# A change to a kernel

A Trainium2 kernel in raw Bass. Each change is traced through the code before it is run; then its result is given, and at the end why.

## The inputs

From the reference program:

~~~python
kernel_name = 'mk_gnn_resnorm_d4_gnn_r8_2c6a7d'
~~~

The reference program's inputs, by name, type and shape:

~~~text
x: float32 [12500, 32]
src: int32 [400000]
dst: int32 [400000]
edge_attr_2: float32 [400000, 2]
edge_attr_3: float32 [400000, 3]
edge_attr_5: float32 [400000, 5]
edge_weight: float32 [400000]
edge_weight1: float32 [400000, 1]
L0_gnn_W: float32 [6, 8, 8]
L1_gnn_weight: float32 [4, 4, 32, 32]
L2_gnn_g: float32 [32, 96]
L2_gnn_mu: float32 [3, 2]
L2_gnn_sigma: float32 [3, 2]
L2_gnn_root: float32 [32, 32]
L2_gnn_bias: float32 [32]
L3_gnn_w1: float32 [1, 64]
L3_gnn_b1: float32 [64]
L3_gnn_w2: float32 [64, 384]
L3_gnn_b2: float32 [384]
~~~

## The kernel

This version passes the check below. Parts that the changes do not touch are left out, as marked.

~~~python
import concourse.bass as bass
from concourse import mybir
from contextlib import ExitStack
import math
F32 = mybir.dt.float32
I32 = mybir.dt.int32
U32 = mybir.dt.uint32
BF16 = mybir.dt.bfloat16
ALU = mybir.AluOpType
ACT = mybir.ActivationFunctionType
AX = mybir.AxisListType
N, E = 12500, 400000
P = 128
TP = E // P
NP, NJ = 125, 100
T = 25
# ... lines 17 to 45 left out
class Count:
    def __init__(self, h):
        self.h, self.n, self.i, self.per, self.first = h, 0, None, 0, 0
# ... lines 49 to 51 left out
    def now(self):
        return self.n if self.i is None else self.i * self.per + self.n
    def enter(self, i, per):
        self.i, self.per, self.first = i, per, self.n
# ... lines 56 to 58 left out
def gnn_kernel(nc, x, src, dst, ea2, ea3, ea5, ew, ew1, W0, W1, G2, MU, SG, ROOT, BIAS, w1, b1, w2, b2, out):
    ctx = ExitStack()
    with ctx:
# ... lines 62 to 67 left out
        def sem(name):
            if name not in sems:
                sems[name] = ctx.enter_context(nc.semaphore("m_" + name))
            return sems[name]
        scan_d = dram("scan", [E, 32])
        T0_d = dram("t0", [N, 128])
        X1_d = dram("x1", [N, 32])
        inj_d = dram("inj", [E + N, 32])
        T2_d = dram("t2", [N, 96])
        T3_d = dram("t3", [N, 32])
        pay_d = dram("pay", [P * NT1, 33])
# ... lines 79 to 88 left out
        endi = sb("endi", [P, NJ], U32)
        endb = sb("endb", [P, 32], U32)
        cross = sb("cross", [P, 4])
        begi = sb("begi", [P, NJ], U32)
        d0i = sb("d0i", [P, 1], I32)
# ... lines 94 to 102 left out
        fe = sb("fe", [P, 1], U32)
        tails = sb("tails", [P, 32])
        frow = sb("frow", [P, 32])
# ... lines 106 to 135 left out
        def barrier(e, name):
            n = barriers[name] = barriers.get(name, 0) + 1
            e.drain().then_inc(sem("bar"), 1)
            e.wait_ge(sem("bar"), 5 * n)
            e.sem_inc(idle2 if name == "sync" else idle, 1)
        def held(e):
            e.sem_inc(idle, 1)
        PARTS = ((0, 24), (24, 24), (48, 24), (72, 28))
# ... lines 144 to 148 left out
        bj = lambda a: a[0:NP, :].unsqueeze(2).to_broadcast([NP, NJ, 32])
# ... lines 150 to 167 left out
        bidx = cv(NJ, U32)
# ... lines 169 to 180 left out
        iob = iop.unsqueeze(1).to_broadcast([P, 5, 125])
# ... lines 182 to 198 left out
        S1 = Spread()
        S1.inj = [cv(32 * T) for _ in range(4)]
        S1.at = [cv(2 * T) for _ in range(4)]
        S1.si = [cv(32 * (T + 1)) for _ in range(2)]
        S1.so = [cv(32 * (T + 1)) for _ in range(2)]
        S1.siv = [a.rearrange("p (f t) -> p f t", f=32) for a in S1.si]
        S1.sov = [a.rearrange("p (f t) -> p f t", f=32) for a in S1.so]
        S1.xb = cv(128 * T)
        S1.xT = [cv(512) for _ in range(2)]
        S1.yw = [cv(512) for _ in range(2)]
        S1.tent = cv(8 * T)
        S1.tu = cv(4 * T)
        S1.pay = [cv(33 * T) for _ in range(4)]
        S1.adr = [cv(T, U32) for _ in range(4)]
        S1.pq, S1.pi, S1.pa = cv(T), cv(T, I32), cv(T)
        S1.wt, S1.wl = cv(128), cv(128)
        assert cv.at <= TOP
        S1.tv = ps[7][:, 0:4 * T]
        S1.cen = ps[7][:, 200:204]
        S1.mr = psall[:, 2048:2048 + 32 * (T + 1)]
        S1.mrv = S1.mr.rearrange("p (f t) -> p f t", f=32)
        QUADS = [(4 * g, 4) for g in range(6)] + [(24, 1)]
# ... lines 221 to 234 left out
        for layer in range(3):
# ... lines 236 to 243 left out
            L.idx = [cv(T, U32) for _ in range(3)]
# ... lines 245 to 250 left out
            L.siv = [a.rearrange("p (f t) -> p f t", f=32) for a in L.si]
            L.sov = [a.rearrange("p (f t) -> p f t", f=32) for a in L.so]
            L.mrv = L.mr.rearrange("p (f t) -> p f t", f=32)
            L.sit = [a[:, :, 1:T + 1].rearrange("p f t -> p t f") for a in L.siv]
# ... lines 255 to 280 left out
        L3.idx = [cv(T, U32) for _ in range(4)]
# ... lines 282 to 298 left out
        GROUPS = [(5 * (g // 2) + 3 * (g % 2), 3 - g % 2) for g in range(10)]
# ... lines 300 to 305 left out
        def b3(a, n):
            return a.unsqueeze(3).to_broadcast([P, a.shape[1], a.shape[2], n])
        def bm2(a, n):
            return a.unsqueeze(2).to_broadcast([P, a.shape[1], n, a.shape[2]])
# ... lines 310 to 334 left out
        def vector_setup(e):
# ... lines 336 to 349 left out
            e.tensor_copy(fe[:, :], fef[:, :]).then_inc(dv.up(), 1)
# ... lines 351 to 361 left out
            e.tensor_tensor(ohh, hhi.unsqueeze(2).to_broadcast([P, C5, 125]), io125[:, :].unsqueeze(1).to_broadcast([P, C5, 125]), ALU.is_equal).then_inc(dv.up(), 1)
            e.tensor_tensor(ohl, hlo.unsqueeze(2).to_broadcast([P, C5, NJ]), io125[:, 0:NJ].unsqueeze(1).to_broadcast([P, C5, NJ]), ALU.is_equal).then_inc(dv.up(), 1)
# ... lines 364 to 384 left out
        def vector_ends(e):
            e.tensor_copy(nid[0:NP], nidi[0:NP, :]).then_inc(dv.up(), 1)
            e.memset(bcf, float(2 * E)).then_inc(dv.up(), 1)
            e.memset(icf, float(2 * E)).then_inc(dv.up(), 1)
# ... lines 389 to 411 left out
            e.tensor_scalar(bcf[0:NP], cnt[0:NP, :], 0.0, float(2 * E), ALU.is_equal, ALU.mult).then_inc(dv.up(), 1)
# ... lines 413 to 419 left out
            e.scalar_tensor_tensor(out=icf[0:NP], in0=icf[0:NP], scalar=float(E), in1=junk[0:NP, 0:NJ], op0=ALU.add, op1=ALU.mult).then_inc(dv.up(), 1)
# ... lines 421 to 458 left out
        def onehot(e, n, sl):
            return e.tensor_tensor(O[sl], h5[:, :, bass.ds(n, 1)].to_broadcast([P, 5, 125]), iob, ALU.is_equal)
        def vector_starts(e):
# ... lines 462 to 489 left out
            for b in range(0, 125, 25):
                after(e)
                e.tensor_tensor(
                    big.rearrange("p (t b) -> p t b", t=27), cum[0:NP, b:b + 25].unsqueeze(1).to_broadcast([NP, 27, 25]),
                    tid[0:NP].unsqueeze(2).to_broadcast([NP, 27, 25]), ALU.is_le).then_inc(dv.up(), 1)
# ... lines 495 to 504 left out
            e.tensor_scalar(lst[0:NP, 1:2], ps[6][0:NP, 1:2], 0.0, float(5 * E), ALU.is_equal, ALU.mult).then_inc(dv.up(), 1)
# ... lines 506 to 518 left out
            e.memset(var[:, 0:32], float(5 * E)).then_inc(dv.up(), 1)
# ... lines 520 to 530 left out
        def vector_chunk1(e, c, i, k):
            s4, s2 = k % 4, k % 2
# ... lines 533 to 543 left out
            pq, pi, pa, ai = S1.pq, S1.pi, S1.pa, S1.adr[s4].bitcast(I32)
            pay = S1.pay[s4].rearrange("p (t c) -> p t c", c=33)
            def outer(t0, t1, name):
                up(e.tensor_tensor(xb[:, t0:t1], so_[:, t0:t1].unsqueeze(2).to_broadcast([P, t1 - t0, 4, 32]),
                                   tv[:, t0:t1].unsqueeze(3).to_broadcast([P, t1 - t0, 4, 32]), ALU.mult), name)
# ... lines 549 to 551 left out
            def rank(q):
# ... lines 553 to 556 left out
                up(e.tensor_reduce(pq[:, 5 * q:5 * q + 5].unsqueeze(2), tm, AX.X, ALU.add))
            def mix(g):
                t0, n = QUADS[g]
# ... lines 560 to 563 left out
                up(e.tensor_tensor(w.rearrange("p (t o a) -> p t o a", t=n, a=4), y,
                                   tu[:, t0:t0 + n].unsqueeze(2).to_broadcast([P, n, 32, 4]), ALU.mult), f"mx{g}")
                prev()
                up(e.tensor_reduce(pay[:, t0:t0 + n, 0:32], w.rearrange("p (t o a) -> p t o a", t=n, a=4), AX.X, ALU.add))
            e.wait_ge(sem(f"at1_{s4}"), nth4(0 if i is None else i, k) * 16)
            e.wait_ge(sem("p1_b"), c * 2 + 2)
            up(e.tensor_tensor(S1.tent.rearrange("p (q m) -> p q m", m=4), S1.at[s4].unsqueeze(2).to_broadcast([P, 2 * T, 4]),
                               S1.cen.unsqueeze(1).to_broadcast([P, 2 * T, 4]), ALU.subtract), "tent")
            up(e.tensor_copy(S1.siv[s2][:, :, 0:1], S1.sov[1 - s2][:, :, T:T + 1]))
# ... lines 573 to 585 left out
            e.wait_ge(sem(f"sc{s4}"), (0 if i is None else i * 400) + (416 if k == 4 else 16))
# ... lines 587 to 608 left out
            up(e.tensor_copy(S1.adr[s4], pa), "adr")
# ... lines 610 to 629 left out
        def vector_rows2(e, c, i, k, b):
# ... lines 631 to 633 left out
            e.tensor_tensor(F1.OHv[b], numbers2(k, b).to_broadcast([P, 4, 5, NJ]),
                            iop[:, 0:NJ].unsqueeze(1).unsqueeze(1).to_broadcast([P, 4, 5, NJ]), ALU.is_equal).then_inc(dv.up(), 1)
# ... lines 636 to 647 left out
        def vector_chunk2(e, c, i, k):
            i_ = 0 if i is None else i
            vector_rows2(e, c, i_, k, 0)
            if i is None:
# ... lines 652 to 673 left out
        def vector_root(e, b):
            j0, nj = PARTS[b]
            to, fr = (a[0:NP, 32 * j0:32 * (j0 + nj)].rearrange("p (j c) -> p j c", c=32) for a in (xr, xs))
            after(e)
            e.tensor_tensor(to, fr, biasg[0:NP, :].unsqueeze(1).to_broadcast([NP, nj, 32]), ALU.add).then_inc(dv.up(), 1)
        def vector_table2(e, b):
            j0, nj = PARTS[b]
# ... lines 681 to 775 left out
        def vector_layer2(e, L, i, k):
# ... lines 777 to 783 left out
            e.tensor_tensor(DV, bm2(a2, 3), mug[:, :].rearrange("p (k d) -> p k d", k=3).unsqueeze(1).to_broadcast([P, T, 3, 2]), ALU.subtract).then_inc(dv.up(), 1)
# ... lines 785 to 787 left out
            e.tensor_tensor(DF, DF, sgg[:, :].unsqueeze(1).to_broadcast([P, T, 6]), ALU.mult).then_inc(dv.up(), 1)
# ... lines 789 to 800 left out
        ORDER = ("mA0 mB0 mA1 mB1 bk0 mA2 mB2 r1 bk1 mA3 mB3 bk2 mA4 mB4 r3 mA5 mB5 r4 al0 mA6 mB6 r5 sc al1 "
# ... lines 802 to 804 left out
        BACK3 = ("bk0", "bk1", "bk2", "sc")
        def v3(c, name):
            return c * PER3 + (mk["base3"] + AT3[name])
        def along3(e, k, j):
            f_ = L3.gb[k % 4][:, :, 8:32].rearrange("p t (j v) -> p t j v", j=3)
            return e.tensor_tensor(L3.gp[j].rearrange("p (t c v) -> p t c v", t=T, c=3), f_[:, :, j].unsqueeze(2).to_broadcast([P, T, 3, 8]),
                                   frp[k % 2][:, :, :, j:j + 1].to_broadcast([P, T, 3, 8]), ALU.mult)
        def back3(e, k, q):
            Sv = L3.sums[k % 2][:, :, 8:32].rearrange("p t (c u) -> p t c u", c=3)
            return e.tensor_tensor(L3.bp[q].rearrange("p (t u o) -> p t u o", t=T, u=8), Sv[:, :, q].unsqueeze(3).to_broadcast([P, T, 8, 3]),
                                   frp[k % 2][:, :, q].unsqueeze(2).to_broadcast([P, T, 8, 3]), ALU.mult)
        def vector_chunk3(e, c, i, k, first=False, last=False):
# ... lines 817 to 825 left out
            def mul(g):
                t0, n = GROUPS[g]
# ... lines 828 to 832 left out
                if g in ONPE:
                    m = 3 * ONPE.index(g)
                    e.tensor_tensor(
                        L3.prodA[:, m:m + 3], Rg[:, :, 0:256].rearrange("p t (v b) -> p t v b", v=16),
                        L3.G[s2][:, t0:t0 + n].unsqueeze(3).to_broadcast([P, n, 16, 16]), ALU.mult).then_inc(dv.up(), 1)
                    e.tensor_tensor(
                        L3.prodE[:, 2 * m:2 * m + 6], Rg[:, :, 256:384].unsqueeze(2).to_broadcast([P, n, 2, 128]),
                        L3.GE[s2][:, t0:t0 + n].rearrange("p t a v -> p (t a) v").unsqueeze(3).to_broadcast([P, 2 * n, 16, 8]), ALU.mult).then_inc(dv.up(), 1)
# ... lines 841 to 844 left out
                e.tensor_tensor(
                    pr[:, :, 0:256].rearrange("p t (b v) -> p t b v", v=16), Rg[:, :, 0:256].rearrange("p t (b v) -> p t b v", v=16),
                    L3.G[s2][:, t0:t0 + n].unsqueeze(2).to_broadcast([P, n, 16, 16]), ALU.mult).then_inc(dv.up(), 1)
                e.tensor_tensor(
                    pr[:, :, 256:512], Rg[:, :, 256:384].unsqueeze(2).to_broadcast([P, n, 2, 128]),
                    L3.GE[s2][:, t0:t0 + n].rearrange("p t a v -> p (t a) v").unsqueeze(2).to_broadcast([P, 2 * n, 8, 16]), ALU.mult).then_inc(dv.up(), 1)
            def red(g):
                t0, n = GROUPS[g]
# ... lines 853 to 855 left out
                e.tensor_reduce(L3.sums[s2][:, t0:t0 + n].rearrange("p t c -> p (t c)"),
# ... lines 857 to 886 left out
            back("sc")
# ... lines 888 to 896 left out
        def vector_back3(e, c, k, name):
# ... lines 898 to 904 left out
            else:
                e.wait_ge(dv.h, v3(c - 1, "sc"))
# ... lines 907 to 917 left out
        def vector_edges3(e):
# ... lines 919 to 940 left out
            dv.n = v3(125, "sc")
        vector_body = {0: vector_layer0, 2: vector_layer2}
        DV_CHUNK = {0: 27, 2: 25}
        def vector_edges(e, layer):
# ... lines 945 to 950 left out
            with e.Fori(0, IT) as i:
                dv.enter(i, per)
                for k in range(BODY):
# ... lines 954 to 957 left out
                    e.tensor_copy(L.siv[s2][:, :, 0:1], prev[:, :, T:T + 1]).then_inc(dv.up(), 1)
# ... lines 959 to 965 left out
        def vector_ends_of(e, layer):
            barrier(e, "vector")
            if layer != 1:
                so_ = L3.so[0] if layer == 3 else layers[layer].sov[(BODY - 1) % 2]
                e.tensor_copy(tails[:, :].unsqueeze(2), so_[:, :, T:T + 1]).then_inc(dv.up(), 1)
# ... lines 971 to 973 left out
                e.wait_ge(sem(f"frow{layer}"), 16)
                e.tensor_tensor(frow[:, :], frow[:, :], ps[7][:, 0:32], ALU.add).then_inc(dv.up(), 1)
                mk[layer, "frow"] = dv.n
# ... lines 977 to 980 left out
            else:
                e.memset(agg[0:NP, :], 0.0).then_inc(dv.up(), 1)
                mk[layer, "frow"] = dv.n
# ... lines 984 to 1000 left out
        def vector_norm(e, layer, b):
            j0, nj = PARTS[b]
# ... lines 1003 to 1005 left out
            each = lambda a: a.unsqueeze(2).to_broadcast([NP, nj, 32])
# ... lines 1007 to 1017 left out
            after(e)
            e.tensor_scalar(M, M, 1.0 / 32, None, ALU.mult).then_inc(dv.up(), 1)
            after(e)
            e.tensor_tensor(X3, X3, each(M), ALU.subtract).then_inc(dv.up(), 1)
            after(e)
            e.tensor_tensor(Q, X, X, ALU.mult).then_inc(dv.up(), 1)
            after(e)
            e.tensor_reduce(V, Q3, AX.X, ALU.add).then_inc(dv.up(), 1)
            after(e)
            e.tensor_scalar(V, V, 1.0 / 32, LN_EPS, ALU.mult, ALU.add).then_inc(dv.up(), 1)
            mk[layer, "var", b] = dv.n
            e.wait_ge(sem("sd"), 4 * layer + b + 1)
            e.reciprocal(D, D).then_inc(dv.up(), 1)
            after(e)
            e.tensor_tensor(X3, X3, each(D), ALU.mult).then_inc(dv.up(), 1)
            mk[layer, "xs", b] = dv.n
        def vector_program(e):
            vector_setup(e)
            barrier(e, "vector")
            vector_table0(e)
            vector_ends(e)
            barrier(e, "vector")
            vector_split_src(e)
# ... lines 1041 to 1047 stand in the diff
            vector_ends_of(e, 1)
            barrier(e, "vector")
            vector_edges(e, 2)
            vector_ends_of(e, 2)
            vector_edges3(e)
            vector_ends_of(e, 3)
            barrier(e, "vector")
        def scalar_setup(e):
            e.dma_start(ew_d[0:E].rearrange("(c p t) -> p c t", c=TP // T, p=P), ew.rearrange("(p c t) -> p c t", p=P, t=T)).then_inc(sem("ld_ew"), 16)
            e.dma_start(ew_d[E:E + P * T].rearrange("(o c) -> o c", o=1), ew[0:P * T].rearrange("(o c) -> o c", o=1)).then_inc(sem("ld_ew"), 16)
            for dst_ap, src_ap in (
                (mug[:, :], MU.rearrange("k d -> (k d)").rearrange("(o c) -> o c", o=1).to_broadcast([P, 6])),
                (sgg[:, :], SG.rearrange("k d -> (k d)").rearrange("(o c) -> o c", o=1).to_broadcast([P, 6])),
                (biasg[:, :], BIAS.rearrange("(o c) -> o c", o=1).to_broadcast([P, 32])),
                (w1c[:, 0:1], w1.rearrange("o c -> c o")),
                (w1c[:, 1:2], b1.rearrange("(c o) -> c o", o=1)),
                (w2a[0:64, :], w2),
                (w2a[64:65, :], b2.rearrange("(o c) -> o c", o=1)),
            ):
                e.dma_start(dst_ap, src_ap).then_inc(sem("ld_small"), 16)
            e.wait_ge(sem("ld_ew"), 32)
            e.wait_ge(sem("ld_small"), 16 * 7)
        def scalar_table(e, layer):
            _, st, xT = tb[layer]
            w = 128 if layer == 0 else 96
            def turned(g):
                s = g % 2
                e.wait_ge(sem(f"t{layer}_tr"), g + 1)
                if g > 1:
                    e.wait_ge(sem(f"t{layer}_mm"), 4 * (g - 1))
                e.activation(xT[s], ps[6 + s][:, 0:NP], ACT.Copy).then_inc(sem(f"t{layer}_xT"), 1)
            turned(0)
            for g in range(25):
                if layer == 2 and g in (6, 12):
                    scalar_root(e, 1, g // 6 + 1)
                if g < 24:
                    turned(g + 1)
                for q in range(4):
                    n = 4 * g + q
                    e.wait_ge(sem(f"t{layer}_mm"), n + 1)
                    if q == 0 and g > 3:
                        e.wait_ge(sem(f"t{layer}_st{g % 4}"), 16 * (g // 4))
                    e.activation(st[g % 4][0:NP, w * q:w * q + w], ps[n % 6][0:NP, 0:w], ACT.Copy).then_inc(sem(f"t{layer}_out"), 1)
        def scalar_chunk1(e, c, i, k):
            i_ = 0 if i is None else i
            s4, s2 = k % 4, k % 2
            e.wait_ge(sem(f"sc{s4}"), (0 if i is None else i * 400) + (416 if k == 4 else 16))
            e.activation(S1.pay[s4].rearrange("p (t c) -> p t c", c=33)[:, :, 32:33], lo[:, bass.ds(c * T, T)].unsqueeze(2), ACT.Copy).then_inc(sem("p1_lo"), 1)
            e.wait_ge(sem(f"inj1_{s4}"), nth4(i_, k) * 16)
            e.wait_ge(dv.h, v1(c - 1, "scan"))
            e.activation(S1.siv[s2][:, :, 1:T + 1].rearrange("p f t -> p t f"), S1.inj[s4].rearrange("p (t f) -> p t f", t=T), ACT.Copy)
            e.activation(S1.mrv[:, :, 1:T + 1], mask[:, bass.ds(c * T, T)].unsqueeze(1).to_broadcast([P, 32, T]), ACT.Copy).then_inc(sem("p1_si"), 1)
            te = S1.tent.rearrange("p (t d m) -> p t d m", t=T, d=2)
            e.wait_ge(dv.h, v1(c, "tent"))
            e.activation(S1.tent, S1.tent, ACT.Abs).then_inc(sem("p1_a"), 1)
            e.wait_ge(sem("p1_a"), c + 1)
            for d, o_ in ((1, S1.tv), (0, S1.tu)):
                e.activation(o_.rearrange("p (t m) -> p t m", t=T), te[:, :, d], ACT.Relu, scale=-1.0 / H3C, bias=ones[:, 0:1]).then_inc(sem("p1_b"), 1)
            for g, (t0, n) in enumerate(QUADS):
                xb = (k + g) % 2
                e.wait_ge(sem("p1_t"), c * 7 + (g + 8))
                e.wait_ge(sem("p1_y"), c * 7 + (g + 1))
                e.activation(S1.xT[xb][:, 0:128 * n], ps[6][:, 0:128 * n], ACT.Copy).then_inc(sem("p1_x"), 1)
        def scalar_spread(e):
# ... lines 1112 to 1120 stand in the diff
                    scalar_chunk1(e, i * 4 + k, i, k)
        def scalar_chunk2(e, c, i, k):
            s2 = k % 2
            e.wait_ge(dv.h, v2_sum(c - 2, 4))
            e.activation(F1.ms[s2], xr[:, bass.ds(c * T, T)], ACT.Copy).then_inc(sem("q_m"), 1)
            e.wait_ge(sem(f"ro1_{s2}"), nth2(0 if i is None else i, k) * 16)
            for b in (1, 3):
                e.wait_ge(sem("q_y"), c * 5 + (b + 6))
                for g in range(4):
                    for j in range(5):
                        m = e.activation(F1.OHv[b][:, g, j], io125[:, 0:NJ], ACT.Abs, scale=-1.0, bias=F1.rowv[s2][:, g, 5 * b + j, 32:33])
                m.then_inc(sem("q_d"), 1)
                e.wait_ge(sem("q_d"), c * 2 + (b + 1) // 2)
                e.activation(F1.OH[b], F1.OH[b], ACT.Relu, scale=-1.0, bias=ones[:, 0:1]).then_inc(sem("q_a"), 1)
            if i is not None:
                scalar_store2(e, c - 1, k - 1)
        def scalar_store2(e, c, k):
            e.wait_ge(dv.h, v2_sum(c, 4))
            e.sem_inc(idle2, 1)
            e.dma_start(fold_d.rearrange("(p t) n -> p (t n)", p=P)[:, bass.ds(c * (T * NJ), T * NJ)] if not isinstance(c, int) else
                        fold_d.rearrange("(p t) n -> p (t n)", p=P)[:, c * (T * NJ):(c + 1) * (T * NJ)], F1.row[k % 2]).then_inc(sem(f"rowd1_{k % 2}"), 16)
        def scalar_fold(e):
            for a in range(2):
# ... lines 1144 to 1163 left out
        def scalar_frames3(e, i, k):
            s2 = k % 2
            e.wait_ge(sem(f"fr3_{s2}"), nth2(i, k) * 16)
            e.activation(ps[7][:, 225 * s2:225 * s2 + 225], L3.fr[s2], ACT.Copy).then_inc(sem("ac_M"), 1)
        def scalar_split3(e, c, k):
# ... lines 1169 to 1171 left out
            e.activation(G[:, :, 0:8], L3.gb[k % 4][:, :, 0:8], ACT.Copy)
            e.activation(G[:, :, 8:16], gv[:, :, 0], ACT.Copy)
            e.activation(GE[:, :, 0, 0:8], gv[:, :, 2], ACT.Copy, scale=-1.0)
            e.activation(GE[:, :, 1, 0:8], gv[:, :, 1], ACT.Copy)
            e.activation(GE[:, :, :, 8:16], gv[:, :, 1:3], ACT.Copy).then_inc(sem("ac_G"), 1)
        def scalar_part3(e, c, k):
            e.wait_ge(dv.h, v3(c - 1, "r9"))
            e.wait_ge(sem("ac_V"), c + 1)
            e.activation(L3.si[(k - 1) % 2][:, :, 0:1], L3.so[k % 2][:, :, T:T + 1], ACT.Copy)
            e.activation(L3.sit[(k - 1) % 2][:, :, 0:8], L3.sums[(k - 1) % 2][:, :, 0:8], ACT.Copy)
        def scalar_vectors3(e, c, k):
            e.wait_ge(sem("pe_b"), c + 2)
            e.activation(L3.sit[(k - 1) % 2][:, :, 8:32], L3.rot.rearrange("p (t f) -> p t f", t=T), ACT.Copy).then_inc(sem("ac_B"), 1)
        def scalar_sums3(e, c, k):
            e.wait_ge(sem("pe_v"), c + 2)
            to = L3.sums[k % 2][:, 0:10].rearrange("p (a t) c -> p a t c", a=2)
            e.activation(to[:, :, 0:3, 0:16], L3.vs[:, 0:96].rearrange("p (a t c) -> p a t c", a=2, t=3), ACT.Copy)
            e.activation(to[:, :, 0:3, 16:32], L3.vs[:, 96:192].rearrange("p (a t c) -> p a t c", a=2, t=3), ACT.Copy).then_inc(sem("ac_V"), 1)
        def scalar_row3(e, c, i, k):
            p2 = (k - 1) % 2
            e.wait_ge(dv.h, v3(c, "sc"))
            e.wait_ge(sem(f"rowd3_{p2}"), nth2(i, k - 1) * 16)
            e.activation(L3.row[p2].rearrange("p (t f) -> p t f", t=T), L3.so[p2][:, :, 1:T + 1].rearrange("p f t -> p t f"), ACT.Copy).then_inc(sem("rowc3"), 1)
            e.wait_ge(sem("rowc3"), c + 2)
            at = (c - 1) * (T * 32)
            e.dma_start(scan_d.rearrange("(p t) f -> p (t f)", p=P)[:, at:at + T * 32] if isinstance(c, int) else
                        scan_d.rearrange("(p t) f -> p (t f)", p=P)[:, bass.ds(at, T * 32)], L3.row[p2]).then_inc(sem(f"rowd3_{p2}"), 16)
        def scalar_chunk3(e, c, i, k, first=False, last=False):
            if not first:
                scalar_part3(e, c, k)
            e.activation(L3.mr[k % 2][:, :, 1:T + 1], mask[:, bass.ds(c * T, T)].unsqueeze(1).to_broadcast([P, 32, T]), ACT.Copy)
# ... lines 1203 to 1214 left out
        def scalar_ready3(e):
# ... lines 1216 to 1220 left out
            e.wait_ge(dv.h, mk[2, "frow"])
# ... lines 1222 to 1236 left out
        def scalar_edges(e, layer):
# ... lines 1238 to 1243 left out
            with e.Fori(0, IT) as i:
                for k in range(BODY):
                    s2 = k % 2
                    e.wait_ge(dv.h, i * per + mk[layer, "scan", k - 1] if k else (i - 1) * per + mk[layer, "scan", BODY - 1])
                    e.activation(L.mrv[:, :, 1:T + 1], mask[:, bass.ds(tt(i, k), T)].unsqueeze(1).to_broadcast([P, 32, T]), ACT.Copy).then_inc(sem(f"am{layer}"), 1)
# ... lines 1249 to 1252 left out
                    e.activation(L.row[s2].rearrange("p (t f) -> p t f", t=T), L.sov[s2][:, :, 1:T + 1].rearrange("p f t -> p t f"), ACT.Copy).then_inc(sem(f"rowc{layer}"), 1)
                    e.wait_ge(sem(f"rowc{layer}"), i * 5 + k + 3)
                    e.dma_start(
                        scan_d.rearrange("(p t) f -> p (t f)", p=P)[:, bass.ds(tt(i, k) * 32, T * 32)], L.row[s2]).then_inc(sem(f"rowd{layer}_{s2}"), 16)
            for s2 in range(2):
                e.wait_ge(sem(f"rowd{layer}_{s2}"), (IT * (3 - s2) + 1) * 16)
        def scalar_root(e, layer, b):
            j0, nj = PARTS[b]
            e.wait_ge(dv.h, mk[layer, "var", b])
            e.activation(sd[0:NP, j0:j0 + nj], var[0:NP, j0:j0 + nj], ACT.Sqrt).then_inc(sem("sd"), 1)
        def scalar_ends_of(e, layer):
            barrier(e, "scalar")
            if layer == 2:
                scalar_ready3(e)
            for b, (j0, nj) in enumerate(PARTS):
                if layer != 1 or b < 2:
                    scalar_root(e, layer, b)
                if layer == 2:
                    e.wait_ge(dv.h, mk[2, "xs", b])
                    fr, to = (a[0:NP, 32 * j0:32 * (j0 + nj)].rearrange("p (n f) -> p n f", f=32) for a in (xs, xr))
                    e.activation(to[:, :, 0:8], fr[:, :, 0:8], ACT.Copy)
                    e.activation(to[:, :, 8:32].rearrange("p n (j v) -> p n j v", j=3), fr[:, :, 8:32].rearrange("p n (v j) -> p n j v", j=3), ACT.Copy).then_inc(sem("t3_in"), 1)
        def scalar_program(e):
            scalar_setup(e)
            barrier(e, "scalar")
            scalar_table(e, 0)
            barrier(e, "scalar")
# ... lines 1280 to 1286 stand in the diff
            scalar_ends_of(e, 1)
            scalar_table(e, 2)
            barrier(e, "scalar")
            scalar_edges(e, 2)
            scalar_ends_of(e, 2)
            scalar_edges3(e)
            scalar_ends_of(e, 3)
            barrier(e, "scalar")
        def tensor_setup(e):
            e.wait_ge(dv.h, mk["dg"])
            e.matmul(ps[0][:, 0:P], ones[:, :], dg, start=True, stop=True).then_inc(sem("pe_setup"), 1)
            e.wait_ge(dv.h, mk["heads"])
            for c in range(C5):
                m = e.matmul(ps[1][0:NP, 0:NJ], ohh[:, c], ohl[:, c], start=c == 0, stop=c == C5 - 1)
            m.then_inc(sem("pe_setup"), 1)
            e.wait_ge(dv.h, mk["hcum"])
            e.matmul(ps[2][0:NP, 0:1], tri[0:NP, 0:NP], hcum[0:NP, NJ - 1:NJ], start=True, stop=True).then_inc(sem("pe_setup"), 1)
        def tensor_table(e, layer):
            wt, _, xT = tb[layer]
            e.wait_ge(sem(f"ld_wt{layer}"), 16 * 3)
            for g in range(25):
                s = g % 2
                for h in ((0, 1) if g == 0 else (g + 1,)):
# ... lines 1310 to 1333 left out
        def tensor_chunk1(e, c, k):
            def turn(g):
                t0, n = QUADS[g]
                e.wait_ge(dv.h, v1(c, "oA" if t0 < 12 else "oB"))
                e.wait_ge(sem("p1_x"), c * 7 + (g + 1))
                for t in range(n):
                    m = e.transpose(ps[6][:, 128 * t:128 * t + 128], S1.xb[:, 128 * (t0 + t):128 * (t0 + t) + 128], ident[:, :])
                m.then_inc(sem("p1_t"), 1)
            def weigh(g):
                t0, n = QUADS[g]
# ... lines 1344 to 1406 left out
        def tensor_chunk3(e, c, k, first=False, last=False):
            hv_ = L3.HS[k % 2].rearrange("h (p t) -> h p t", p=P)
            def radial(g):
                t0, n = GROUPS[g]
# ... lines 1411 to 1413 left out
                for t in range(n):
                    m = e.matmul(ps[BANK[g] + t][:, 0:384], hv_[:, :, t0 + t], L3.w2v if g in ONPE else w2r[:, :], start=True, stop=True)
# ... lines 1416 to 1475 left out
                tensor_turn3(e, L3.bp, q, "pe_b")
        def tensor_edges(e, layer):
            L = layers[layer]
            if layer == 0:
                both(e, ones[0:1, :], zr[0:1].rearrange("p (a b) -> p a b", a=5)[:, :, 0:125], True).then_inc(sem("cnt_pe"), 5)
            barrier(e, "tensor")
            if layer == 0:
                with e.Fori(0, IT) as i:
                    for k in range(BODY):
                        tensor_layer0(e, L, i, k)
        def tensor_ends_of(e, layer):
            barrier(e, "tensor")
            if layer != 1:
                e.wait_ge(dv.h, mk[layer, "tails"])
                e.matmul(ps[7][:, 0:32], mfix[:, :], tails[:, :], start=True, stop=True).then_inc(sem(f"pe_tail{layer}"), 1)
            if layer == 0:
                tensor_starts(e)
        def tensor_program(e):
            tensor_setup(e)
            barrier(e, "tensor")
            tensor_table(e, 0)
            barrier(e, "tensor")
# ... lines 1498 to 1504 stand in the diff
            tensor_ends_of(e, 1)
            tensor_table(e, 2)
            barrier(e, "tensor")
            tensor_edges(e, 2)
            tensor_ends_of(e, 2)
            tensor_edges3(e)
            tensor_ends_of(e, 3)
            barrier(e, "tensor")
        def gpsimd_setup(e):
            e.iota(nidi[:, :], [[1, NJ]], base=0, channel_multiplier=NJ).then_inc(sem("po_setup"), 1)
            e.iota(io_i, [[1, 125]], base=0, channel_multiplier=0).then_inc(sem("po_setup"), 1)
            e.iota(pidi[:, :], [[0, 1]], base=TP - 1, channel_multiplier=TP).then_inc(sem("po_setup"), 1)
            e.memset(ones[:, :], 1.0).then_inc(sem("po_setup"), 1)
            e.memset(ident[:, :], 0.0).then_inc(sem("po_setup"), 1)
            e.wait_ge(sem("po_setup"), 5)
            e.affine_select(out=ident[:, :], in_=ident[:, :], compare_op=ALU.not_equal, fill=1.0,
                            base=0, pattern=[[-1, P]], channel_multiplier=1).then_inc(sem("po_setup"), 1)
            e.affine_select(out=tri[:, :], in_=ones[:, :], compare_op=ALU.is_gt, fill=0.0,
                            base=0, pattern=[[1, P]], channel_multiplier=-1).then_inc(sem("po_setup"), 2)
        def gpsimd_ends(e):
            e.wait_ge(dv.h, mk["bidx"])
            for j in range(NJ):
                if j > 5:
                    e.wait_ge(dv.h, mk["blk", j - 6])
                e.indirect_dma_start(
                    blk[j % 6], None, dblk, bass.IndirectOffsetOnAxis(ap=bidx[:, j:j + 1], axis=0)).then_inc(sem(f"bg{j % 6}"), 16)
        def gpsimd_chunk1(e, c, i, k):
            s4 = k % 4
            e.wait_ge(dv.h, v1(c, "adr"))
            held(e)
            e.wait_ge(sem("p1_lo"), c + 1)
            held(e)
            for t in range(T):
# ... lines 1538 to 1546 stand in the diff
                for k in range(1, 5):
                    gpsimd_chunk1(e, i * 4 + k, i, k)
            for s in range(4):
                e.wait_ge(sem(f"sc{s}"), (32 if s == 0 else 31) * 400 + 16)
            held(e)
        def gpsimd_chunk3(e, c, i, k):
            s = k % 4
            e.wait_ge(sem(f"ix3_{s}"), nth4(i, k) * 16)
            held(e)
            e.wait_ge(dv.h, v3(c - 4, "mA0"))
            held(e)
            for t in range(T):
                e.indirect_dma_start(
                    L3.gb[s][:, t], None, T3_d, bass.IndirectOffsetOnAxis(ap=L3.idx[s][:, t:t + 1], axis=0)).then_inc(sem(f"g3_{s}"), 16)
        def gpsimd_edges3(e):
            e.wait_ge(sem("st_t3"), 64)
            held(e)
            gpsimd_chunk3(e, 0, 0, 0)
            with e.Fori(0, 31) as i:
                for k in range(1, 5):
                    gpsimd_chunk3(e, i * 4 + k, i, k)
        def gpsimd_edges(e, layer):
            L = layers[layer]
            barrier(e, "gpsimd")
            with e.Fori(0, IT) as i:
                for k in range(BODY):
# ... lines 1573 to 1578 left out
                    for t in range(T):
                        e.indirect_dma_start(
                            L.gb[s][:, t * L.CW:(t + 1) * L.CW], None, L.tab,
                            bass.IndirectOffsetOnAxis(ap=L.idx[s][:, t:t + 1], axis=0)).then_inc(sem(f"g{layer}_{s}"), 16)
        def gpsimd_ends_of(e, layer):
            barrier(e, "gpsimd")
            if layer == 0:
                e.iota(tid_i, [[1, 27]], base=0, channel_multiplier=27).then_inc(sem("po_tid"), 1)
            if layer != 1:
                e.indirect_dma_start(frow[:, :], None, scan_d, bass.IndirectOffsetOnAxis(ap=fe[:, 0:1], axis=0)).then_inc(sem(f"frow{layer}"), 16)
                e.wait_ge(dv.h, mk[layer, "frow"])
                e.indirect_dma_start(scan_d, bass.IndirectOffsetOnAxis(ap=fe[:, 0:1], axis=0), frow[:, :], None).then_inc(sem(f"frow{layer}"), 16)
                e.wait_ge(sem(f"frow{layer}"), 32)
            else:
                e.wait_ge(dv.h, mk[layer, "frow"])
            if layer == 1:
                for f in range(32):
                    e.indirect_dma_start(
                        agg[:, NJ * f:NJ * f + NJ], None, fold_d,
                        bass.IndirectOffsetOnAxis(ap=endb[:, f:f + 1], axis=0), bounds_check=P * Q1 - 1, oob_is_err=False).then_inc(sem("ng1"), 16)
                return
            for b, (j0, nj) in enumerate(PARTS):
                for j in range(j0, j0 + nj):
                    e.indirect_dma_start(
                        agg[:, 32 * j:32 * j + 32], None, scan_d,
                        bass.IndirectOffsetOnAxis(ap=endi[:, j:j + 1], axis=0), bounds_check=E - 1, oob_is_err=False).then_inc(sem(f"ng_{b}"), 16)
# ... lines 1605 to 1616 stand in the diff
            gpsimd_ends(e)
            barrier(e, "gpsimd")
# ... lines 1619 to 1625 stand in the diff
            gpsimd_ends_of(e, 1)
            barrier(e, "gpsimd")
            gpsimd_edges(e, 2)
            gpsimd_ends_of(e, 2)
            gpsimd_edges3(e)
            gpsimd_ends_of(e, 3)
            barrier(e, "gpsimd")
        def sync_setup(e):
            e.dma_start(dsti, dst_v).then_inc(sem("ld_dst"), 16)
            e.wait_ge(dv.h, 1)
            e.dma_start(xs[0:NP, :], x_v).then_inc(sem("ld_x"), 16)
            e.dma_start(d0i[:, :], dst_v[:, 0:1]).then_inc(sem("ld_d0i"), 16)
            e.dma_start(heads, dst.rearrange("(p c b) -> p c b", p=P, b=BL)[:, :, 0]).then_inc(sem("ld_heads"), 16)
            e.wait_ge(sem("ld_x"), 16)
            e.wait_ge(sem("ld_d0i"), 16)
        def sync_table(e, layer):
            wt, st, _ = tb[layer]
            if layer == 0:
                e.wait_ge(dv.h, mk["wt0"])
                for k in (0, 2):
                    e.dma_start(wt[0:8, (0 if k == 0 else 8):(8 if k == 0 else 16)], W0[k]).then_inc(sem("ld_w0"), 16)
                for j in range(3):
# ... lines 1648 to 1656 left out
            for q in range(1, 4):
                e.dma_start(wt[32 * q:32 * q + 32], wt[0:32]).then_inc(sem(f"ld_wt{layer}"), 16)
            tab, w = (T0_d, 512) if layer == 0 else (T2_d, 384)
            for g in range(25):
                s = g % 4
                e.wait_ge(sem(f"t{layer}_out"), 4 * g + 4)
                e.dma_start(tab.rearrange("(p j) c -> p (j c)", p=NP)[:, w * g:w * g + w], st[s][0:NP]).then_inc(sem(f"t{layer}_st{s}"), 16)
            for s in range(4):
                e.wait_ge(sem(f"t{layer}_st{s}"), 16 * (7 if s == 0 else 6))
        def sync_ends(e):
            e.wait_ge(dv.h, mk["cle"])
            e.dma_start(cle_d[1:N + 1].rearrange("(p j) -> p j", p=NP), cle[0:NP]).then_inc(sem("st_cle"), 16)
            e.dma_start(cle_d[0:1].rearrange("(p j) -> p j", p=1), cst[0:1, 0:1]).then_inc(sem("st_cle"), 16)
            e.wait_ge(sem("st_cle"), 32)
            e.dma_start(prevc[0:NP], cle_d[0:N].rearrange("(p j) -> p j", p=NP)).then_inc(sem("ld_prevc"), 16)
        def sync_chunk1(e, c, k):
            s4 = k % 4
            e.wait_ge(sem("p1_si"), c + 1)
            e.sem_inc(idle2, 1)
            e.dma_start(S1.inj[s4], inj_d[0:E, :].rearrange("(p t) f -> p (t f)", p=P)[:, bass.ds(c * (32 * T), 32 * T)]).then_inc(sem(f"inj1_{s4}"), 16)
            e.wait_ge(dv.h, v1(c - 4, "tent"))
            e.sem_inc(idle2, 1)
# ... lines 1679 to 1691 stand in the diff
            e.sem_inc(idle2, 1)
            e.dma_start(F1.rows[s2].rearrange("p (g w) -> p g w", g=4),
                        pay_d.rearrange("(p g q) c -> p g (q c)", p=P, g=4)[:, :, bass.ds(c * (33 * T), 33 * T)]).then_inc(sem(f"ro1_{s2}"), 16)
        def sync_fold(e):
            barrier(e, "sync")
            sync_chunk2(e, 0, 0)
            with e.Fori(0, NC1 // 4) as i:
                for k in range(1, 5):
                    sync_chunk2(e, i * 4 + k, k)
        def sync_rows3(e, c, i, k):
            s = k % 4
            e.wait_ge(dv.h, v3(c - 4, "mA0"))
            e.sem_inc(idle2, 1)
            e.dma_start(L3.idx[s].bitcast(I32), src_v[:, bass.ds(c * T, T)]).then_inc(sem(f"ix3_{s}"), 16)
        def sync_attr3(e, c, k):
            s = k % 2
            e.dma_start(L3.fr[s], Y_d[:, bass.ds(c * (T * 9), T * 9)]).then_inc(sem(f"fr3_{s}"), 16)
            e.dma_start(L3.ds[s][0:64], ew_d.rearrange("(o c) -> o c", o=1)[:, bass.ds(c * (P * T), P * T)].to_broadcast([64, P * T])).then_inc(sem(f"ds3_{s}"), 16)
        def sync_edges3(e):
            with e.Fori(0, 31) as i:
                for k in range(1, 5):
                    c = i * 4 + k
# ... lines 1714 to 1721 left out
        def sync_edges(e, layer):
# ... lines 1723 to 1727 left out
            with e.Fori(0, IT) as i:
                for k in range(BODY):
# ... lines 1730 to 1734 left out
                    e.dma_start(L.idx[s].bitcast(I32), src_v[:, bass.ds(tt(i, k), T)]).then_inc(sem(f"ix{layer}_{s}"), 16)
                    if layer == 0:
                        for o, w_, a_ in ((0, 1, ew1), (1, 3, ea3), (4, 5, ea5)):
                            e.dma_start(L.at[s][:, o * T:(o + w_) * T], a_.rearrange("(p t) d -> p (t d)", p=P)[:, bass.ds(tt(i, k) * w_, T * w_)]).then_inc(sem(f"at0_{s}"), 16)
                        e.dma_start(pay_d.rearrange("(p t) c -> p (t c)", p=P)[:, bass.ds(i * 4356 + k * 858, 924 if k == 4 else 858)], agg[:, 0:924 if k == 4 else 858]).then_inc(sem("fill_p"), 16)
                        e.dma_start(inj_d[0:E, :].rearrange("(p t) f -> p (t f)", p=P)[:, bass.ds(tt(i, k) * 32, 800)], agg[:, 924:1724]).then_inc(sem("fill_z"), 16)
                    elif layer == 2:
                        e.dma_start(L.at[s], ea2.rearrange("(p t) d -> p (t d)", p=P)[:, bass.ds(tt(i, k) * 2, T * 2)]).then_inc(sem(f"at2_{s}"), 16)
                        e.wait_ge(dv.h, (i - ago) * per + mk[2, "Rn", b_])
                        e.sem_inc(idle2, 1)
                        e.dma_start(L.dirs[s], ea3.rearrange("(p t) d -> p (t d)", p=P)[:, bass.ds(tt(i, k) * 3, T * 3)]).then_inc(sem(f"dr2_{s}"), 16)
                    if layer == 2:
                        e.wait_ge(dv.h, i * per + mk[2, "Y", k])
                        e.sem_inc(idle2, 1)
                        e.dma_start(Y_d[:, bass.ds(tt(i, k) * 9, T * 9)], L.YS[s]).then_inc(sem(f"yst{s}"), 16)
            if layer == 0:
                e.wait_ge(sem("fill_p"), 125 * 16)
                e.wait_ge(sem("fill_z"), 125 * 16)
            if layer == 2:
                e.dma_start(Y_d[:, TP * 9:(TP + T) * 9], L.YS[1]).then_inc(sem("yst1"), 16)
                for k, last in ((0, 3), (1, 4), (2, 2)):
                    e.wait_ge(sem(f"yst{k}"), nth3(IT - 1, last) * 16 + (32 if k == 1 else 16))
        def sync_ends_of(e, layer):
            barrier(e, "sync")
            if layer == 0:
                e.wait_ge(dv.h, mk["til"])
                e.dma_start(til_d.rearrange("(p j) -> p j", p=NP), tilb[0:NP]).then_inc(sem("st_til"), 16)
                e.wait_ge(sem("st_til"), 16)
                for g in range(4):
                    e.dma_start(kc[32 * g:32 * g + 32], til_d[g * Q1:g * Q1 + Q1].rearrange("(o t) -> o t", o=1).to_broadcast([32, Q1])).then_inc(sem("ld_kc"), 16)
                e.wait_ge(sem("ld_kc"), 16 * 4)
# ... lines 1766 to 1775 stand in the diff
                                fold_d.rearrange("(g f t) n -> g f t n", g=4, f=32)[r:r + 1, :, Q1 - 1].to_broadcast([NP, 32, NJ])).then_inc(sem("ld_tail"), 16)
                e.wait_ge(sem("ld_tail"), 16 * 3)
            if layer == 2:
                sync_rows3(e, 0, 0, 0)
                sync_attr3(e, 0, 0)
                sync_attr3(e, 1, 1)
                for b, (j0, nj) in enumerate(PARTS):
                    e.wait_ge(sem("t3_in"), b + 1)
                    e.dma_start(T3_d.rearrange("(p j) c -> p (j c)", p=NP)[:, 32 * j0:32 * (j0 + nj)], xr[0:NP, 32 * j0:32 * (j0 + nj)]).then_inc(sem("st_t3"), 16)
            if layer == 3:
                for b, (j0, nj) in enumerate(PARTS):
                    e.wait_ge(dv.h, mk[3, "xs", b])
                    e.dma_start(out.rearrange("(p j) f -> p (j f)", p=NP)[:, 32 * j0:32 * (j0 + nj)], xs[0:NP, 32 * j0:32 * (j0 + nj)]).then_inc(sem("out"), 16)
                e.wait_ge(sem("out"), 64)
        def sync_program(e):
            sync_setup(e)
            barrier(e, "sync")
            sync_table(e, 0)
            sync_ends(e)
            barrier(e, "sync")
            e.dma_start(swi, src_v).then_inc(sem("ld_src"), 16)
# ... lines 1797 to 1803 stand in the diff
            sync_ends_of(e, 1)
            sync_table(e, 2)
            barrier(e, "sync")
            sync_edges(e, 2)
            sync_ends_of(e, 2)
            sync_edges3(e)
            sync_ends_of(e, 3)
            barrier(e, "sync")
        blk_ = ctx.enter_context(nc.Block())
        blk_.vector(vector_program)
        blk_.scalar(scalar_program)
        blk_.tensor(tensor_program)
        blk_.gpsimd(gpsimd_program)
        blk_.sync(sync_program)
_INS = ["x", "src", "dst", "edge_attr_2", "edge_attr_3", "edge_attr_5", "edge_weight", "edge_weight1", "L0_gnn_W",
        "L1_gnn_weight", "L2_gnn_g", "L2_gnn_mu", "L2_gnn_sigma", "L2_gnn_root", "L2_gnn_bias", "L3_gnn_w1",
        "L3_gnn_b1", "L3_gnn_w2", "L3_gnn_b2"]
def kernel(**inputs):
    import numpy as _np
    import concourse.bacc as _bacc
    from concourse.bass_utils import run_bass_kernel_spmd as _run
    nc = _bacc.Bacc("TRN2", target_bir_lowering=False, num_devices=1)
# ... lines 1826 to 1834 left out
~~~

## The check

Each version is built for the chip and then run in the instruction-level simulator with its race detector on. The run must end, and the outputs must be finite and agree with the reference within bounds. A version can fail by a data race, a semaphore race, a deadlock, NaN or inf, wrong values, a read of memory that it has not written, or a refusal by the build. The simulator fills memory that was never written with NaN and refuses most reads of bytes that still belong to an earlier tile.

## Change 1, to the kernel above

~~~diff
--- before.py
+++ after.py
@@ -1041,7 +1041,6 @@
             barrier(e, "vector")
             vector_edges(e, 0)
             vector_ends_of(e, 0)
-            barrier(e, "vector")
             vector_spread(e)
             barrier(e, "vector")
             vector_fold(e)
@@ -1112,9 +1111,9 @@
             e.sem_inc(sem("p1_b"), 2)
             e.sem_inc(sem("p1_si"), 4)
             e.sem_inc(sem("p1_x"), 1)
-            barrier(e, "scalar")
             e.wait_ge(sem("ld_wt1"), 64)
             e.activation(S1.wt.rearrange("p (o a) -> p o a", a=4), S1.wl.rearrange("p (a o) -> p o a", a=4), ACT.Copy).then_inc(sem("p1_w"), 1)
+            barrier(e, "scalar")
             scalar_chunk1(e, 0, None, 0)
             with e.Fori(0, 31) as i:
                 for k in range(1, 5):
@@ -1280,7 +1279,6 @@
             barrier(e, "scalar")
             scalar_edges(e, 0)
             scalar_ends_of(e, 0)
-            barrier(e, "scalar")
             scalar_spread(e)
             barrier(e, "scalar")
             scalar_fold(e)
@@ -1498,7 +1496,6 @@
             barrier(e, "tensor")
             tensor_edges(e, 0)
             tensor_ends_of(e, 0)
-            barrier(e, "tensor")
             tensor_spread(e)
             barrier(e, "tensor")
             tensor_fold(e)
@@ -1538,9 +1535,6 @@
                 e.indirect_dma_start(
                     pay_d, bass.IndirectOffsetOnAxis(ap=S1.adr[s4][:, t:t + 1], axis=0), S1.pay[s4][:, 33 * t:33 * t + 33], None).then_inc(sem(f"sc{s4}"), 16)
         def gpsimd_spread(e):
-            for s in range(4):
-                e.indirect_dma_start(
-                    S1.pay[s][:, 0:32], None, scan_d, bass.IndirectOffsetOnAxis(ap=fe[:, 0:1], axis=0)).then_inc(sem(f"sc{s}"), 16)
             barrier(e, "gpsimd")
             gpsimd_chunk1(e, 0, None, 0)
             with e.Fori(0, 31) as i:
@@ -1605,12 +1599,18 @@
             if layer == 0:
                 for b, (j0, nj) in enumerate(PARTS):
                     e.wait_ge(dv.h, mk[0, "xs", b])
+                    if b == 2:
+                        e.wait_ge(sem("st_x1"), 64)
+                        e.indirect_dma_start(frow[:, :], None, X1_d, bass.IndirectOffsetOnAxis(ap=d0i[:, :].bitcast(U32), axis=0)).then_inc(sem("ld_d0"), 16)
+                        for s in range(4):
+                            e.indirect_dma_start(
+                                S1.pay[s][:, 0:32], None, scan_d, bass.IndirectOffsetOnAxis(ap=fe[:, 0:1], axis=0)).then_inc(sem(f"sc{s}"), 16)
+                    if b == 3:
+                        e.wait_ge(sem("st_d0"), 16)
                     for j in range(j0, j0 + nj):
                         e.indirect_dma_start(
                             inj_d, bass.IndirectOffsetOnAxis(ap=begi[:, j:j + 1], axis=0), xs[:, 32 * j:32 * j + 32], None,
                             bounds_check=E + N - 1, oob_is_err=False).then_inc(sem("injs"), 16)
-                e.wait_ge(sem("st_x1"), 64)
-                e.indirect_dma_start(frow[:, :], None, X1_d, bass.IndirectOffsetOnAxis(ap=d0i[:, :].bitcast(U32), axis=0)).then_inc(sem("ld_d0"), 16)
         def gpsimd_program(e):
             gpsimd_setup(e)
             barrier(e, "gpsimd")
@@ -1619,7 +1619,6 @@
             barrier(e, "gpsimd")
             gpsimd_edges(e, 0)
             gpsimd_ends_of(e, 0)
-            barrier(e, "gpsimd")
             gpsimd_spread(e)
             barrier(e, "gpsimd")
             barrier(e, "gpsimd")
@@ -1679,13 +1678,10 @@
             e.dma_start(S1.at[s4], ea2.rearrange("(p t) d -> p (t d)", p=P)[:, bass.ds(c * (2 * T), 2 * T)]).then_inc(sem(f"at1_{s4}"), 16)
         def sync_spread(e):
             barrier(e, "sync")
-            for b in range(4):
-                e.dma_start(S1.wl[32 * b:32 * b + 32].rearrange("p (a o) -> p a o", o=32), W1[:, b].rearrange("a i o -> i a o")).then_inc(sem("ld_wt1"), 16)
             sync_chunk1(e, 0, 0)
             with e.Fori(0, 31) as i:
                 for k in range(1, 5):
                     sync_chunk1(e, i * 4 + k, k)
-            e.wait_ge(sem("ld_wt1"), 64)
         def sync_chunk2(e, c, k):
             s2 = k % 2
             e.wait_ge(sem("q_y"), c * 5 + 5)
@@ -1766,10 +1762,13 @@
                 for b, (j0, nj) in enumerate(PARTS):
                     e.wait_ge(dv.h, mk[0, "xs", b])
                     e.dma_start(X1_d.rearrange("(p j) c -> p (j c)", p=NP)[:, 32 * j0:32 * (j0 + nj)], xs[0:NP, 32 * j0:32 * (j0 + nj)]).then_inc(sem("st_x1"), 16)
-                e.wait_ge(sem("injs"), 16 * NJ)
+                for q in range(4):
+                    e.dma_start(S1.wl[32 * q:32 * q + 32].rearrange("p (a o) -> p a o", o=32), W1[:, q].rearrange("a i o -> i a o")).then_inc(sem("ld_wt1"), 16)
                 e.wait_ge(sem("ld_d0"), 16)
+                e.wait_ge(sem("injs"), 16 * PARTS[2][0])
                 e.dma_start(inj_d[0:E, :].rearrange("(p t) f -> p t f", p=P)[:, 0], frow[:, :]).then_inc(sem("st_d0"), 16)
                 e.wait_ge(sem("st_d0"), 16)
+                e.wait_ge(sem("injs"), 16 * NJ)
             if layer == 1:
                 for r in range(3):
                     e.dma_start(F1.tail[r][0:NP].rearrange("p (f n) -> p f n", f=32),
@@ -1797,7 +1796,6 @@
             barrier(e, "sync")
             sync_edges(e, 0)
             sync_ends_of(e, 0)
-            barrier(e, "sync")
             sync_spread(e)
             barrier(e, "sync")
             sync_fold(e)
~~~

### Trace

1. The hunks, in order.
- Vector, scalar, tensor, gpsimd and sync programs: each loses the barrier between `ends_of(…, 0)` and `spread`.
- `scalar_spread`: its barrier moves below the `ld_wt1` wait and the copy of `S1.wl` into `S1.wt`.
- `gpsimd_spread`: four gathers from `scan_d` into `S1.pay[s]`, on `sc0..sc3`, leave.
- `gpsimd_ends_of(0)`: at `b == 2` come the `st_x1` wait, the `ld_d0` gather into `frow` and those four gathers. At `b == 3` comes a wait on `st_d0`.
- `sync_spread`: four `wl` loads and the closing wait on 64 leave.
- `sync_ends_of(0)`: the `wl` loads enter. The `injs` wait is split into 16·48 before the `st_d0` store and 16·100 after it.

2. Barrier arithmetic. `barrier` counts per engine name and waits for `5 * n`. Exactly one call is removed from each of five programs, so the nth call on each engine still pairs with the nth on the others. Scalar's call changes place within its stream, not in number.

3. Can the moved scalar wait hang? Scalar now waits `ld_wt1 >= 64` before its barrier. Sync issues the four loads (4·16 = 64) inside `sync_ends_of`, also before its own spread barrier. Sync reaches them after `dv.h >= mk[0, "xs", 3]`, which needs scalar's `sd` increments for layer 0. Scalar makes those in `scalar_ends_of`, before `scalar_spread`. No cycle.

4. The new handshake, run by hand. `PARTS` gives 24, 24, 24 and 28 columns.
- Gpsimd: `b = 0` and `b = 1` issue 48 scatters to `inj_d`, worth 768 on `injs`.
- At `b = 2` gpsimd waits `st_x1 >= 64`. Sync issues the four X1 stores after xs 0..3, and no wait of sync's in that loop depends on gpsimd's `st_x1` wait or anything after it.
- Gpsimd issues `ld_d0`, the four gathers, then at once the 24 scatters of part 2.
- Sync waits `ld_d0 >= 16`, then `injs >= 768`, and stores `st_d0`.
- Gpsimd at `b = 3` waits `st_d0 >= 16`, then issues 28 scatters. Sync ends with `injs >= 1600`.
Every needed count is reachable: 48·16 exists before sync's first wait depends on it, and 100·16 at the end. Deadlock is out.

5. Operands of the moved gathers. `frow` was last read by the scatter into `scan_d`, closed by `e.wait_ge(sem(f"frow{layer}"), 32)` on gpsimd before this loop. The same wait orders the corrected `scan_d` rows before the gathers from `scan_d`. `X1_d` is complete at `st_x1 >= 64`, all four stores of that semaphore. `d0i` was loaded under `ld_d0i` at setup. The accesses are the old ones, on the same engine.

6. `sc{s}`: the first increment is 16 per slot from the gather, and scalar and vector wait for 16 at the first chunk, then `i * 400 + …`. The scatters that add to `sc` come after the `adr` wait, which follows vector's wait on 16. The order within each `sc` holds.

7. Does `S1.pay` share bytes with scratch still used by part 3 of `vector_norm`? At `b = 2` gpsimd has passed `st_x1 >= 64`, and sync issued the last X1 store only after `mk[0, "xs", 3]`. Vector's norm is therefore finished before any `pay` byte is written. The `wl` loads follow the same value in sync's own stream. Addresses of other users, such as the `kc` region, are in lines left out and are not guessed at.

8. What can satisfy `e.wait_ge(sem("injs"), 16 * PARTS[2][0])`? The threshold is 768 and is meant for columns 0 to 47. After `ld_d0` is issued, however, gpsimd issues columns 48 to 71 with the same `.then_inc(sem("injs"), 16)`, and no wait stands between them and sync's wait. While sync waits, up to 72 DMAs, worth 1152, may be incrementing. The Trainium skill's DMA page says that DMAs in flight on one semaphore can fill each other's count, and that completion across the 16 engines is unordered. Taken alone, without the `ld_d0` wait, a mix of partial increments could reach 768 with an early scatter still in flight.

9. Does sync's `ld_d0` wait imply the first 48? `ld_d0` was issued after them on the same queue; the skill's DMA page says that a later k = 1 DMA's completion says nothing of an earlier k = 16 DMA's other 15 engines, and whether that reaches `ld_d0` is not checked here. Gpsimd itself never waits on `injs` before `b == 2`. The `st_x1` wait concerns sync's stores only. The suspicion is left open here: different increments may be able to meet this wait. The earlier text waited for 1600, the total of all increments, which has no such ambiguity. The final 1600 wait is still a total and is sound.

10. Memory consequence. `st_d0` writes `inj_d` rows `p * 3125`. The part 2 scatters write `inj_d` rows named by `begi[:, 48:72]` and are not ordered with it in either direction: gpsimd waits for `st_d0` only at `b == 3`. Where a node's first edge lies on such a row, both write it. The values there would be the same node row of X1, so wrong numbers are unlikely, but the pair is an unordered write. Whether a node of part 2 begins on such a row depends on the data.

11. The remaining places. Scalar's `sem_inc` priming of `p1_b`, `p1_si` and `p1_x` now runs without a preceding barrier. The printed consumers of those are in the chunk code after spread's barrier. The wait on `ld_wt1` is a full total. `wt` is written after `wl` has landed. The bodies of vector's and tensor's spread setup are left out.

12. Weighing. The `injs` threshold wait looks ambiguous and precedes the `st_d0` store, so a semaphore race is the likely first report. Next comes a data race on `inj_d` between `st_d0` and the scatters of part 2, dependent on rows or on how coarsely the indirect write is tracked. A hang is excluded, and wrong values are improbable. The forecast is a failure by a semaphore race.

Verdict before the run: it fails with a semaphore race (chance of passing: 13 in 100).

### Result

The version failed with a data race.

~~~text
RaceCondition: Single-core race (core 0)
WRITE(d_inj) without proper synchronization with prior op WRITE(d_inj) that updates m_injs to 816, but this WRITE only waited on m_injs >= 768. Both are SDMA packets (numbered per (queue, engine) ring, over the whole run, in the order their producers registered them): prior is packet #3382 on SWDGE queue 0 (qPoolDynamic) engine 8; current is packets on HWDGE queue of SP (qSPDynamicHW) engines 0,1,2,3,4,5,6,7,8,9,10,11,12,13,14,15 (#815 on engine 0): different DMA queues, and nothing but a waited semaphore orders packets across queues. Remedy: wait the earlier DMA's semaphore before issuing the [cut]
Prior Instruction I-11490 :  PL DMACopy out=[dt.float32@d_inj_set:[[32, 412500], [1, 32]]] in=[dt.float32@s_x_set+1600:[[3200, 128], [1, 32]], dt.uint32@s_begi_set+50:[[100, 128], [1, 1]], R[Pool_val_412499_11488]] queue=qPoolDynamic mode=Copy oob_is_err=False cce_op=AluOpType.bypass single_packet=False ant_dge_precooked=False  update:S[m_injs]+=16
Current Instruction I-13975 :  SP DMACopy wait:S[m_injs]>=768 out=[dt.float32@d_inj_set:[[100000, 128], [1, 32]]] in=[dt.float32@s_frow_set:[[32, 128], [1, 32]]] queue=qSPDynamicHW mode=Copy oob_is_err=True cce_op=AluOpType.bypass single_packet=False ant_dge_precooked=True  update:S[m_st_d0]+=16
~~~

## Trying a fix

Step 10 found this: the prior write is column 50's scatter (`s_begi_set+50`, count 51·16 = 816), in part 2; the `st_d0` store waited only for 768. The remedy text is cut. The store must count all 72 scatters issued before the `b == 3` wait: 1152.

~~~diff
--- before.py
+++ after.py
@@ -1766,5 +1766,5 @@
                     e.dma_start(S1.wl[32 * q:32 * q + 32].rearrange("p (a o) -> p a o", o=32), W1[:, q].rearrange("a i o -> i a o")).then_inc(sem("ld_wt1"), 16)
                 e.wait_ge(sem("ld_d0"), 16)
-                e.wait_ge(sem("injs"), 16 * PARTS[2][0])
+                e.wait_ge(sem("injs"), 16 * PARTS[3][0])
                 e.dma_start(inj_d[0:E, :].rearrange("(p t) f -> p t f", p=P)[:, 0], frow[:, :]).then_inc(sem("st_d0"), 16)
                 e.wait_ge(sem("st_d0"), 16)
~~~

At 1152 the wait counts every scatter of parts 0 to 2. Part 3's 28 scatters follow gpsimd's `st_d0` wait, hence the store, so they can neither fill that count nor overlap the store. No cycle arises: gpsimd issues all 72 before waiting. Part 3 may rewrite a stored row with the same X1 values. The main remaining risk is scratch sharing bytes with the early `S1.pay` or `S1.wl` writes, in left-out lines. Chance of passing: 83 in 100.

The patched version passed the check.

The run confirms that 1152 closes the race under the check; nothing was run on a chip. The patch cures the fault. It gives up part 2's overlap with the store and keeps part 3's split. By the printed code another cure is to place the `st_d0` wait before part 2's scatters: 768 would then count every scatter issued by then. That version was not run. The risk named in left-out lines was a guess; the passing run reported nothing there.

## Why change 1 failed

The message gives the rule: only a waited semaphore orders packets across queues. The Trainium skill's DMA page agrees that, without a wait on the completion semaphore, nothing orders DMAs across engines. In the kernel before the change, `e.wait_ge(sem("injs"), 16 * NJ)` stood before the store and covered every scatter. Harm on a chip is unclear: on a shared row both writes likely carry the same node's values.

The trace in hindsight. Step 10 had the reported pair. Step 12 misjudged it, ranking it below step 8 as "dependent on rows or on how coarsely the indirect write is tracked"; it assumed without a check that step 8's count was ambiguous and would be reported first.

The printed code does not show how the race detector tracks an indirect write. The part 2 scatters and the store are unordered on every schedule, and the scatter's destination is the whole of `inj_d`, picked by `begi` at run time with `bounds_check=E + N - 1`.

The run did not report step 8's ambiguity, and the `ld_d0` wait that sync passed first speaks against it: by the DMA page all 16 engines post a SWDGE DMA's +1, each after that engine's earlier writes. Increments that a wait does not count are safe when they are ordered after the wait, or after the increments it counts. In the patched version the wait counts part 2, and part 3's increments follow it through `st_d0`.

To carry over. When a wait for all DMAs on a semaphore is cut to a partial count, list the DMAs still issued between that count and the next handshake. Treat each that can write the same bytes as unordered against the access that the wait guarded, unless another wait orders the two.
